# A change to a kernel

A Trainium2 kernel in raw Bass. Each change is traced through the code before it is run; then its result is given, and at the end why.

## The inputs

The reference program's inputs, by name, type and shape:

~~~text
x: float32 [4, 512, 256]
ctx_1024: float32 [4, 512, 256]
g_xattn: float32 [1]
g_ffn: float32 [1]
L0_xattn_Wq: float32 [256, 256]
L0_xattn_bq: float32 [256]
L0_xattn_Wk: float32 [256, 256]
L0_xattn_bk: float32 [256]
L0_xattn_Wv: float32 [256, 256]
L0_xattn_bv: float32 [256]
L0_xattn_Wo: float32 [256, 256]
L0_xattn_bo: float32 [256]
L0_ffn_w_router: float32 [256, 8]
L0_ffn_fc1_w: float32 [8, 256, 512]
L0_ffn_fc2_w: float32 [8, 256, 256]
L0_ffn_gate_w: float32 [256, 512]
L0_ffn_up_w: float32 [256, 512]
L0_ffn_down_w: float32 [512, 256]
~~~

## The kernel

This version passes the check below. Parts that the changes do not touch are left out, as marked.

~~~python
from contextlib import ExitStack
import concourse.bass as bass
from concourse import mybir
P = 128
ALU = mybir.AluOpType
ACT = mybir.ActivationFunctionType
AX = mybir.AxisListType
F32 = mybir.dt.float32
BF16 = mybir.dt.bfloat16
U32 = mybir.dt.uint32
I32 = mybir.dt.int32
def flamingo_layer(nc, x, ctxT, g_xattn, g_ffn, WqT, bq, WkT, bk, WvT, bv, WoT, bo,
                   w_router, fc1_w, fc2_w, gate_w, up_w, down_w, out):
    B, S, D = x.shape
    H = 16
    DK = D // H
    T = B * S
    NT = T // P
    TB = S // P
    DC = D // P
    E = fc1_w.shape[0]
# ... lines 22 to 25 left out
    G = 4
    NG = H // G
    GROUPS = B * NG
    TERMS = 6
    Q_PART = [0, 1, 2, 0, 1, 0]
    K_PART = [0, 0, 0, 1, 1, 2]
# ... lines 32 to 37 stand in the diff
    PASSES = SLOTS // UN
# ... lines 39 to 45 stand in the diff
    slot_x = nc.dram_tensor("slot_x", (ROWS, D), F32, kind="Internal").ap()
    slot_y = nc.dram_tensor("slot_y", (SLOTS * P, D), F32, kind="Internal").ap()
    with ExitStack() as stack:
        def sb(name, shape, dt=F32):
            return stack.enter_context(nc.sbuf_tensor(name, shape, dt))
        def sem(name):
            return stack.enter_context(nc.semaphore(name))
        def sems(name, n):
# ... lines 54 to 59 stand in the diff
        wgate = sb("wgate", [P, DC, ISH])
        wup = sb("wup", [P, DC, ISH])
        wdown = sb("wdown", [P, IC, D])
        fc2 = sb("fc2", [P, IE // P, E, D])
        bias_qk = sb("bias_qk", [P, 2, DC])
        bias_sc = sb("bias_sc", [P, 2, DC])
# ... lines 66 to 69 left out
        X = sb("X", [P, NT, D])
        CH = sb("CH", [P, NT, D])
        ZERO = sb("ZERO", [P, D])
        stats = sb("stats", [P, NT, 6])
        mv = sb("mv", [P, NT, 2])
        var_eps = sb("var_eps", [P, NT])
        rstd = sb("rstd", [P, NT])
        minus_half = sb("minus_half", [P, NT])
# ... lines 78 to 99 stand in the diff
        CTT = R2[:, 0:2048].rearrange("p (s c n) -> p s c n", s=2, c=DC)
        AO = R2[:, 2048:4096].rearrange("p (s n) -> p s n", s=4)
        CTT0 = R1[:, 5120:6144].rearrange("p (c n) -> p c n", c=DC)
        AO0 = R1[:, 4096:5120].rearrange("p (s n) -> p s n", s=2)
        H2T = R1[:, 0:4096].rearrange("p (c n) -> p c n", c=DC)
        SG = R2[:, 4096:5120].rearrange("p (s n) -> p s n", s=2)
        HS = R1[:, 4096:8192].rearrange("p (s c n) -> p s c n", s=2, c=IC)
        XG = R4[:, 0:768].rearrange("p (s d) -> p s d", s=UN)
        XGT = R4[:, 768:1536].rearrange("p (s d) -> p s d", s=UN)
        HE = R4[:, 1536:2304].rearrange("p (s d) -> p s d", s=UN)
        HET = R4[:, 2304:3072].rearrange("p (s d) -> p s d", s=UN)
        SE = R2[:, 5120:5888].rearrange("p (s d) -> p s d", s=UN)
        YE = R2[:, 5888:6656].rearrange("p (s d) -> p s d", s=UN)
        NGA = 8
        GA = R3[:, 0:2 * NGA * D].rearrange("p (s k d) -> p s k d", s=NGA, k=2)
        FO = R3[:, 4096:4096 + NGA * D].rearrange("p (s d) -> p s d", s=NGA)
        LG = sb("LG", [P, NT, E])
        mx8 = sb("mx8", [P, NT, 8])
        ix8 = sb("ix8", [P, NT, 8], U32)
        ixf = sb("ixf", [P, NT, 2])
        io8 = sb("io8", [P, E])
        io16 = sb("io16", [P, NT])
        io40 = sb("io40", [P, SLOTS])
        ecap = sb("ecap", [P, E])
        OH = sb("OH", [P, NT, 2, E])
        OHS = sb("OHS", [P, NT, E])
        PRE = sb("PRE", [P, NT + 1, E])
        RK = sb("RK", [P, TB, E])
        PM = sb("PM", [P, NT, 2, E])
        posf = sb("posf", [P, NT, 2])
        pos = sb("pos", [P, NT, 2], U32)
        back = sb("back", [P, NT, 2])
        pos_y = sb("pos_y", [P, NT, 2], U32)
        cnt_gt = sb("cnt_gt", [P, E, NT])
# ... lines 134 to 142 left out
        sc = sb("sc", [P, 4, NT])
        scg = sb("scg", [P, 2, NT])
        w_in = {n: sem(f"w_in_{n}") for n in ("q", "k", "v", "o", "router", "shared", "fc1", "fc2", "bias", "small")}
        x_in = sems("x_in", B)
        ct_in = sems("ct_in", 2)
        const_ready, consts = sem("const_ready"), sem("consts")
        scaled = sem("scaled")
# ... lines 150 to 157 stand in the diff
        kones = sem("kones")
        smax_done, max_ready = sem("smax_done"), sem("max_ready")
        mt_done, m1_ready, m2_ready = sem("mt_done"), sem("m1_ready"), sem("m2_ready")
        m_in = sems("m_in", 2)
        st_done, exp_done, pv_done, ot_ready = sem("st_done"), sem("exp_done"), sem("pv_done"), sem("ot_ready")
        ot_t, rden_ready, ctx_ready = sem("ot_t"), sem("rden_ready"), sem("ctx_ready")
        ct_t, ctt_ready, wo_done, ao_ready, x1_ready = (sem(n) for n in ("ct_t", "ctt_ready", "wo_done", "ao_ready", "x1_ready"))
        h2_ready, h2_t, h2t_ready, lg_done, lg_ready = (sem(n) for n in ("h2_ready", "h2_t", "h2t_ready", "lg_done", "lg_ready"))
        dve_route, chosen, ranked, placed = sem("dve_route"), sem("chosen"), sem("ranked"), sem("placed")
        counted, table_ready, gap_ready, exp_sc = sem("counted"), sem("table_ready"), sem("gap_ready"), sem("exp_sc")
        pos_y_ready = sem("pos_y_ready")
        zero_ready, zero_out, padded, scattered = sem("zero_ready"), sem("zero_out"), sem("padded"), sem("scattered")
        gu_done, silu_ready, hs_ready, down_done, base_ready = (sem(n) for n in ("gu_done", "silu_ready", "hs_ready", "down_done", "base_ready"))
        xg_in = sems("xg_in", UN)
        xg_t, xgt_ready, h1_done, se_ready, he_ready, he1 = (sem(n) for n in ("xg_t", "xgt_ready", "h1_done", "se_ready", "he_ready", "he1"))
        he_t, het_ready, y_done, y_ready = (sem(n) for n in ("he_t", "het_ready", "y_done", "y_ready"))
        y_out = sems("y_out", UN)
        ga_in = sems("ga_in", 2 * NGA)
        fo1, fo_ready = sem("fo1"), sem("fo_ready")
        fo_out = sems("fo_out", NGA)
        block = stack.enter_context(nc.Block())
        def wait(eng, s, n):
            if not isinstance(n, int) or n > 0:
                eng.wait_ge(s, n)
# ... lines 182 to 190 left out
        EARLY = 4 * G
        def smax_schedule(i, kt):
            s = 4 * i + 6 + kt
            return s if s < GROUPS * G else None
        OUT_AT = TB + 1
        M2_AT = 2 * TB + 2
# ... lines 197 to 202 stand in the diff
            return c if b else 4 + c
        def wo_bank(b, h):
            return 2 + h if b else 4 + h
        @block.sync
        def _(sp):
            sp.dma_start(CT[:, 0, :, :], ctxT[:, 0:S].rearrange("(c p) n -> p c n", p=P)).then_inc(ct_in[0], 16)
            sp.dma_start(W["v"][:, :, :], WvT.rearrange("(c p) n -> p c n", p=P)).then_inc(w_in["v"], 16)
            sp.dma_start(W["k"][:, :, :], WkT.rearrange("(c p) n -> p c n", p=P)).then_inc(w_in["k"], 16)
            sp.dma_start(W["q"][:, :, :], WqT.rearrange("(c p) n -> p c n", p=P)).then_inc(w_in["q"], 16)
            sp.dma_start(CT[:, 1, :, :], ctxT[:, S:2 * S].rearrange("(c p) n -> p c n", p=P)).then_inc(ct_in[1], 16)
            for b in range(2, B):
# ... lines 214 to 243 stand in the diff
                    sp.dma_start(QS[i % NG][KS + part:KS + part + 1, :, :].rearrange("p h n -> p (h n)"),
                                 mparts[:, i % 2, part, :]).then_inc(m_in[i % 2], 16)
            store_parts(0)
            parts_stored(0)
# ... lines 248 to 256 left out
            for i in range(GROUPS):
                if i + 3 < GROUPS:
                    load_group(i + 3)
                if i + 1 < GROUPS:
                    load_max(i + 1)
                if i == 1:
                    for t_, src in ((wgate, gate_w), (wup, up_w), (wdown, down_w)):
                        sp.dma_start(t_[:, :, :], src.rearrange("(c p) n -> p c n", p=P)).then_inc(w_in["shared"], 16)
# ... lines 265 to 273 left out
                if i == 2 + E // 2:
                    sp.wait_ge(zero_ready, 1)
                    sp.dma_start(slot_x[E * CAP:ROWS, :].rearrange("(n p) d -> p n d", p=P),
                                 ZERO[:, :].unsqueeze(1).to_broadcast([P, SPARE, D])).then_inc(zero_out, 16)
            pad_row = [sp.alloc_register(f"pad_row_{e}") for e in range(E)]
            load_row = [sp.alloc_register(f"load_row_{u}") for u in range(UN)]
            def rows_at(register, last):
                return bass.ds(sp.snap(register, min_val=0, max_val=last), P)
# ... lines 282 to 289 left out
            sp.wait_ge(scattered, 16 * 2 * NT)
            for u in range(UN):
                sp.dma_start(XG[:, u, :], slot_x[rows_at(load_row[u], ROWS - P), :]).then_inc(xg_in[u], 16)
            def slot_dmas(it, u, first, last):
                j = it * UN + u
                if not last:
# ... lines 296 to 306 left out
            for t in range(NT):
                b, q = divmod(t, TB)
                sp.wait_ge(fo_ready, t + 1)
                sp.dma_start(out[b, q * P:(q + 1) * P, :], FO[:, t % NGA, :]).then_inc(fo_out[t % NGA], 16)
            for n in range(NGA):
                sp.wait_ge(fo_out[n], 16 * (NT // NGA))
        @block.gpsimd
        def _(pool):
            nc.gpsimd.memset(ident[:, :], 0.0).then_inc(const_ready, 1)
            nc.gpsimd.memset(before[:, :], 1.0).then_inc(const_ready, 1)
            nc.gpsimd.memset(ones[:, :], 1.0).then_inc(consts, 1)
            nc.gpsimd.memset(minus_half[:, :], -0.5).then_inc(consts, 1)
            nc.gpsimd.memset(ZERO[:, :], 0.0).then_inc(zero_ready, 1)
            pool.wait_ge(const_ready, 2)
            nc.gpsimd.affine_select(out=ident[:, :], in_=ident[:, :], compare_op=ALU.not_equal, fill=1.0, base=0,
                                    pattern=[[-1, P]], channel_multiplier=1).then_inc(consts, 1)
            nc.gpsimd.affine_select(out=before[:, :], in_=before[:, :], compare_op=ALU.is_gt, fill=0.0, base=0,
                                    pattern=[[1, P]], channel_multiplier=-1).then_inc(consts, 1)
            nc.gpsimd.iota(io8[:, :], [[1, E]], base=0, channel_multiplier=0,
                           allow_small_or_imprecise_dtypes=True).then_inc(consts, 1)
            nc.gpsimd.iota(io16[:, :], [[P, NT]], base=0, channel_multiplier=0,
                           allow_small_or_imprecise_dtypes=True).then_inc(consts, 1)
            nc.gpsimd.iota(io40[:, :], [[1, SLOTS]], base=0, channel_multiplier=0,
                           allow_small_or_imprecise_dtypes=True).then_inc(consts, 1)
# ... lines 331 to 337 stand in the diff
                sl = slice(b * TB, (b + 1) * TB)
                nc.gpsimd.tensor_tensor(rstd[:, sl], var_eps[:, sl], minus_half[:, sl], ALU.pow).then_inc(ln_rstd, 1)
            for g in range(NG):
                pool.wait_ge(kones, g) if g else pool.wait_ge(ln_rstd, B)
                nc.gpsimd.memset(KST[g][KS:KM, :, :], 1.0).then_inc(kones, 1)
            pool.wait_ge(kones, NG)
# ... lines 344 to 347 left out
            def scatter(b):
                pool.wait_ge(placed, b + 1)
                for t in range(b * TB, (b + 1) * TB):
                    for k in range(2):
                        nc.gpsimd.indirect_dma_start(slot_x, bass.IndirectOffsetOnAxis(ap=pos[:, t, k:k + 1], axis=0),
                                                     CH[:, t, :], None).then_inc(scattered, 16)
# ... lines 354 to 362 left out
            for t in range(NT):
# ... lines 364 to 370 left out
        def _(act):
            act.dma_start(X[:, 0:TB, :], x[0].rearrange("(t p) d -> p t d", p=P)).then_inc(x_in[0], 16)
            for t_, src in ((bias_qk[:, 0, :], bq), (bias_qk[:, 1, :], bk), (bv_row[:, :], bv.partition_broadcast(P))):
                act.dma_start(t_, src).then_inc(w_in["bias"], 16)
            act.dma_start(X[:, TB:2 * TB, :], x[1].rearrange("(t p) d -> p t d", p=P)).then_inc(x_in[1], 16)
            for t_, src in ((gates[:, 0:1], g_xattn), (gates[:, 1:2], g_ffn), (bo_row[:, :], bo)):
                act.dma_start(t_, src.partition_broadcast(P)).then_inc(w_in["small"], 16)
            act.wait_ge(w_in["bias"], 48)
            nc.scalar.activation(bias_sc[:, 0, :], bias_qk[:, 0, :], ACT.Copy, scale=0.25).then_inc(scaled, 1)
            nc.scalar.activation(bias_sc[:, 1, :], bias_qk[:, 1, :], ACT.Copy).then_inc(scaled, 1)
            act.wait_ge(scaled, 2)
            def xnt_copy(b):
                if b >= 2:
                    act.wait_ge(qk_done, 4 * (b - 1))
# ... lines 385 to 409 stand in the diff
                act.wait_ge(mt_done, i + 1)
                if i >= 2:
                    act.wait_ge(m_in[i % 2], 32 * (i // 2))
                nc.scalar.copy(mparts[:, i % 2, 0, :], PS[0:G * TB, 7, 0:P]).then_inc(m1_ready, 1)
            def out_copy(i):
                act.wait_ge(pv_done, TB * (i + 1))
                if i >= 2:
                    act.wait_ge(ot_t, i - 1)
                nc.scalar.copy(OT[i % 2], PS[:, 6, :]).then_inc(ot_ready, 1)
            for i in range(GROUPS):
                if i == 0:
                    m_first(0)
                for kt in range(TB):
                    for j in range(G):
# ... lines 424 to 430 stand in the diff
                            m_first(i + 1)
            out_copy(GROUPS - 1)
            def ctt_first(b):
# ... lines 434 to 456 left out
            for b in range(1, BE):
                for c in range(IC):
                    silu(b, c)
                if b == 1:
                    act.wait_ge(gap_ready, 1)
                    nc.scalar.activation(sc[:, 1, :], sc[:, 0, :], ACT.Exp).then_inc(exp_sc, 1)
# ... lines 463 to 467 left out
            def slot_acts(it, u, first, last):
                j = it * UN + u
                act.wait_ge(h1_done, j + 1)
                wait(act, he_ready, j - UN + 1)
                nc.scalar.activation(SE[:, u, :], PS[:, 1 + u, 0:IE], ACT.Silu).then_inc(se_ready, 1)
                if not (last and u == UN - 1):
# ... lines 474 to 483 left out
        def _(dve):
            def layernorm(b, n0):
                sl = slice(b * TB, (b + 1) * TB)
                for t in range(TB):
                    nc.vector.bn_stats(stats[:, b * TB + t, :], X[:, b * TB + t, :]).then_inc(ln_stats, 1)
                dve.wait_ge(ln_stats, 4 * (n0 + b + 1))
                for t in range(TB):
                    nc.vector.bn_aggr(mv[:, b * TB + t, :], stats[:, b * TB + t, :]).then_inc(ln_mv, 1)
                dve.wait_ge(ln_mv, 4 * (n0 + b + 1))
                nc.vector.tensor_scalar(var_eps[:, sl], mv[:, sl, 1], EPS, None, ALU.add).then_inc(ln_ve, 1)
            def normalise(b, n0, dst, ready):
                dve.wait_ge(ln_rstd, n0 + b + 1)
                for t in range(TB):
                    tt = b * TB + t
                    nc.vector.tensor_scalar(dst(t), X[:, tt, :], mv[:, tt, 0:1], rstd[:, tt:tt + 1],
                                            ALU.subtract, ALU.mult).then_inc(ready, 1)
            def one_max(n):
                s, qt = divmod(n, TB)
                i, j = divmod(s, G)
# ... lines 503 to 509 stand in the diff
                if b >= 3:
# ... lines 511 to 557 stand in the diff
            def m_second(i):
                dve.wait_ge(m1_ready, i + 1)
                nc.vector.tensor_tensor(mparts[:, i % 2, 1, :], PS[0:G * TB, 7, 0:P], mparts[:, i % 2, 0, :],
                                        ALU.subtract).then_inc(m2_ready, 1)
# ... lines 562 to 577 stand in the diff
            def ctt_second(b):
                dve.wait_ge(ct_t, 2 * b + 2)
                if b >= 2:
# ... lines 581 to 585 left out
            def residual(b):
                for h in range(2):
# ... lines 588 to 592 left out
                    nc.vector.tensor_tensor(ao(n).rearrange("p (t d) -> p t d", t=2),
                                            PS[:, wo_bank(b, h), :].rearrange("p (t d) -> p t d", t=2),
                                            bo_row[:, :].unsqueeze(1).to_broadcast([P, 2, D]), ALU.add).then_inc(ao_ready, 1)
                    dve.wait_ge(ao_ready, n + 1)
                    nc.vector.scalar_tensor_tensor(out=X[:, tt, :], in0=ao(n).rearrange("p (t d) -> p t d", t=2),
                                                   scalar=tg[:, 0:1], in1=X[:, tt, :], op0=ALU.mult, op1=ALU.add)\
                        .then_inc(x1_ready, 1)
            def statistics(b):
                dve.wait_ge(x1_ready, 2 * b + 2)
                layernorm(b, B)
# ... lines 603 to 605 left out
            for n in range(EARLY, 6 * TB):
                one_max(n)
            for i in range(GROUPS):
                for kt in range(TB):
                    s = smax_schedule(i, kt)
                    for qt in range(TB):
                        if s is not None:
                            one_max(TB * s + qt)
                        if i:
# ... lines 615 to 630 stand in the diff
            def logits(b):
                dve.wait_ge(lg_done, b + 1)
                nc.vector.tensor_copy(LG[:, b * TB:(b + 1) * TB, :],
                                      PS[:, 6, 0:TB * E].rearrange("p (t e) -> p t e", t=TB)).then_inc(lg_ready, 1)
            def hidden(b, c):
# ... lines 636 to 639 left out
                nc.vector.tensor_tensor(HS[:, b % 2, c, :], SG[:, n % 2, :], PS[:, 2 * (n % 2) + 1, :], ALU.mult)\
                    .then_inc(hs_ready, 1)
            def shared_out(b, h):
                dve.wait_ge(down_done, 2 * b + h + 1)
                tt = slice(b * TB + 2 * h, b * TB + 2 * h + 2)
                nc.vector.scalar_tensor_tensor(out=X[:, tt, :], in0=PS[:, 6 + h, :].rearrange("p (t d) -> p t d", t=2),
                                               scalar=tg[:, 1:2], in1=X[:, tt, :], op0=ALU.mult, op1=ALU.add)\
# ... lines 647 to 657 left out
            def choose(b):
# ... lines 659 to 664 left out
                step(nc.vector.tensor_tensor(OH[:, sl, :, :], io8[:, :].unsqueeze(1).unsqueeze(1).to_broadcast([P, TB, 2, E]),
                                             ixf[:, sl, :].unsqueeze(3).to_broadcast([P, TB, 2, E]), ALU.is_equal))
                step(nc.vector.tensor_tensor(OHS[:, sl, :], OH[:, sl, 0, :], OH[:, sl, 1, :], ALU.add))
                for t in tiles:
                    ins = nc.vector.tensor_tensor(PRE[:, t + 1, :], PRE[:, t, :], OHS[:, t, :], ALU.add)
# ... lines 670 to 674 left out
            def place(b):
                sl = slice(b * TB, (b + 1) * TB)
                dve.wait_ge(ranked, b + 1)
                step(nc.vector.tensor_tensor(RK[:, :, :], PS[:, 7, b * TB * E:(b + 1) * TB * E].rearrange("p (t e) -> p t e", t=TB),
                                             ecap[:, :].unsqueeze(1).to_broadcast([P, TB, E]), ALU.add))
# ... lines 680 to 684 left out
            def tabulate():
# ... lines 686 to 689 left out
                nc.vector.tensor_tensor(pad[:, :], PS[0:1, 7, NT * E:(NT + 1) * E], ecap[0:1, :], ALU.add).then_inc(table_ready, 1)
                step(nc.vector.tensor_reduce(tl[:, 0, :], cnt_gt[:, :, :], AX.X, ALU.add))
                src = 0
                for n, d in enumerate((1, 2, 4)):
# ... lines 694 to 696 left out
                    src = to
# ... lines 698 to 704 left out
                nc.vector.scalar_tensor_tensor(out=row[:, :], in0=io40[0:1, :], scalar=float(P), in1=rowf[:, :],
                                               op0=ALU.mult, op1=ALU.add).then_inc(table_ready, 1)
                nc.vector.tensor_scalar(eid[:, :], eidf[:, :], float(E - 1), None, ALU.min).then_inc(table_ready, 1)
            def place_results():
# ... lines 709 to 714 left out
                nc.vector.tensor_tensor(pos_y[:, :, :], posf[:, :, :], back[:, :, :], ALU.add).then_inc(pos_y_ready, 1)
            dve.wait_ge(consts, 9)
# ... lines 717 to 738 left out
            nc.vector.tensor_tensor(sc[:, 0, :], mx8[:, :, 1], mx8[:, :, 0], ALU.subtract).then_inc(gap_ready, 1)
# ... lines 740 to 758 left out
            def slot_result(it, u):
                dve.wait_ge(y_done, it * UN + u + 1)
                wait(dve, y_out[u], it * 16)
                nc.vector.tensor_copy(YE[:, u, :], PS[:, 5 + u, 0:D]).then_inc(y_ready, 1)
            def slot_products(it, u, first, last):
                j = it * UN + u
                dve.wait_ge(se_ready, j + 1)
                wait(dve, he_t, j - UN + 1)
                nc.vector.tensor_tensor(HE[:, u, :], SE[:, u, :], PS[:, 1 + u, IE:I2], ALU.mult).then_inc(he_ready, 1)
                if u == UN - 1:
                    slot_result(it, 0)
                elif not first:
# ... lines 771 to 774 left out
            def combine(t):
# ... lines 776 to 779 left out
                nc.vector.scalar_tensor_tensor(out=X[:, t, :], in0=GA[:, n, 0, :], scalar=scg[:, 0, t:t + 1],
                                               in1=X[:, t, :], op0=ALU.mult, op1=ALU.add).then_inc(fo1, 1)
# ... lines 782 to 784 left out
                nc.vector.scalar_tensor_tensor(out=FO[:, n, :], in0=GA[:, n, 1, :], scalar=scg[:, 1, t:t + 1],
                                               in1=X[:, t, :], op0=ALU.mult, op1=ALU.add).then_inc(fo_ready, 1)
            done = iter(range(NT))
# ... lines 788 to 800 left out
        def _(pe):
            mm = nc.tensor.matmul
            pe.wait_ge(consts, 3)
            def rows_transpose(b):
                for c in range(DC):
                    pe.wait_ge(xn_ready, TB * (b + 1))
                    if b:
                        pe.wait_ge(xnt_ready, 2 * b)
                    for t in range(TB):
                        last = nc.tensor.transpose(PS[:, c, t * P:(t + 1) * P], XN[:, b % 2, t, c * P:(c + 1) * P], ident[:, :])
                    last.then_inc(xt_done, 1)
            def scores_for_max(n):
                s, qt = divmod(n, TB)
# ... lines 814 to 823 stand in the diff
                if b >= 3:
# ... lines 825 to 888 stand in the diff
                        pe.wait_ge(exp_done, G * TB * GROUPS)
                        pe.wait_ge(ctt_ready, 2 * b)
                    for t in range(TB):
                        last = nc.tensor.transpose(PS[:, ctt_bank(b, c), t * P:(t + 1) * P], CH[:, b * TB + t, c * P:(c + 1) * P], ident[:, :])
                    last.then_inc(ct_t, 1)
            def out_projection(b):
                pe.wait_ge(w_in["o"], 16)
                pe.wait_ge(ctt_ready, 2 * (b + 1))
                for t in range(TB):
                    if b:
                        pe.wait_ge(ao_ready, 2 * (b - 1) + t // 2 + 1)
                    for c in range(DC):
                        last = mm(PS[:, wo_bank(b, t // 2), (t % 2) * D:(t % 2 + 1) * D], ctt(b, c)[:, t * P:(t + 1) * P],
                                  W["o"][:, c, :], start=(c == 0), stop=(c == DC - 1))
                    if t % 2:
                        last.then_inc(wo_done, 1)
            for n in early:
                scores_for_max(n)
# ... lines 907 to 913 stand in the diff
                if i < NG:
# ... lines 915 to 923 stand in the diff
                    mx = [lambda n=TB * s + qt: scores_for_max(n) for qt in range(TB)] if s is not None else \
                        [lambda: None] * TB
                    scores(kt, 0)
                    scores(kt, 1)
                    mx[0]()
                    scores(kt, 2)
                    mx[1]()
                    if kt:
                        values(i, kt - 1)
                    elif i:
                        values(i - 1, TB - 1)
                    if kt == 1 and i:
                        out_transpose(i - 1)
                    mx[2]()
                    if kt == 2 and i + 1 < GROUPS:
                        max_transpose(i + 1)
                    scores(kt, 3)
                    mx[3]()
                    if i == GROUPS - 1 and kt == 1:
                        ctx_transpose(0)
                    if i == GROUPS - 1 and kt == 3:
                        out_projection(0)
            values(GROUPS - 1, TB - 1)
            out_transpose(GROUPS - 1)
            def h2_transpose(b):
                for c in range(DC):
# ... lines 950 to 953 left out
                    for t in range(TB):
                        last = nc.tensor.transpose(PS[:, 4 + c, t * P:(t + 1) * P], CH[:, b * TB + t, c * P:(c + 1) * P], ident[:, :])
                    last.then_inc(h2_t, 1)
            def router(b):
# ... lines 958 to 961 left out
                for t in range(TB):
                    for c in range(DC):
                        last = mm(PS[:, 6, t * E:(t + 1) * E], H2T[:, c, b * S + t * P:b * S + (t + 1) * P], wr[:, c, :],
                                  start=(c == 0), stop=(c == DC - 1))
                last.then_inc(lg_done, 1)
            def gate_up(b, c):
# ... lines 968 to 974 left out
                for k, w in enumerate((wgate, wup)):
                    for d in range(DC):
                        last = mm(PS[:, 2 * (n % 2) + k, :], w[:, d, c * P:(c + 1) * P], H2T[:, d, b * S:(b + 1) * S],
                                  start=(d == 0), stop=(d == DC - 1))
                last.then_inc(gu_done, 1)
            def down(b):
# ... lines 981 to 983 left out
                for t in range(TB):
                    if b:
                        pe.wait_ge(base_ready, 2 * (b - 1) + t // 2 + 1)
                    for c in range(IC):
                        last = mm(PS[:, 6 + t // 2, (t % 2) * D:(t % 2 + 1) * D], HS[:, b % 2, c, t * P:(t + 1) * P],
                                  wdown[:, c, :], start=(c == 0), stop=(c == IC - 1))
                    if t % 2:
                        last.then_inc(down_done, 1)
            def rank(b):
                sl = slice(b * TB, (b + 1) * TB)
                at = PS[:, 7, b * TB * E:(b + 1) * TB * E]
                pe.wait_ge(ctx_ready, TB * GROUPS)
                pe.wait_ge(chosen, b + 1)
                if b:
                    pe.wait_ge(placed, b)
                mm(at, before[:, :], OHS[:, sl, :].rearrange("p t e -> p (t e)"), start=True, stop=False)
                mm(at, ones[:, :], PRE[:, sl, :].rearrange("p t e -> p (t e)"), start=False, stop=True).then_inc(ranked, 1)
            def count():
                pe.wait_ge(placed, B)
                mm(PS[:, 7, NT * E:(NT + 1) * E], ones[:, :], PRE[:, NT, :], start=True, stop=True).then_inc(counted, 1)
            pe.wait_ge(consts, 9)
# ... lines 1005 to 1041 left out
            def transpose_rows(it, u):
                pe.wait_ge(xg_in[u], (it + 1) * 16)
                wait(pe, xgt_ready, it * UN + u)
                for c in range(DC):
                    last = nc.tensor.transpose(PS[:, 0, c * P:(c + 1) * P], XG[:, u, c * P:(c + 1) * P], ident[:, :])
                last.then_inc(xg_t, 1)
            def transpose_hidden(j, u):
                pe.wait_ge(he_ready, j + 1)
                wait(pe, het_ready, j)
                for c in range(IE // P):
                    last = nc.tensor.transpose(PS[:, 4, c * P:(c + 1) * P], HE[:, u, c * P:(c + 1) * P], ident[:, :])
                last.then_inc(he_t, 1)
            def second_product(j, u):
                e = expert_of(expert2[u])
                pe.wait_ge(het_ready, j + 1)
                wait(pe, y_ready, j - UN + 1)
                for c in range(IE // P):
                    last = mm(PS[:, 5 + u, 0:D], HET[:, u, c * P:(c + 1) * P], fc2[:, c, e, :],
                              start=(c == 0), stop=(c == IE // P - 1))
                last.then_inc(y_done, 1)
            def slot_matmuls(it, u, first, last):
# ... lines 1063 to 1065 left out
                wait(pe, he_ready, j - UN + 1)
# ... lines 1067 to 1101 left out
def kernel(**inputs):
# ... lines 1103 to 1106 left out
    B, S, D = a['x'].shape
# ... lines 1108 to 1126 left out
~~~

## The check

Each version is built for the chip and then run in the instruction-level simulator with its race detector on. The run must end, and the outputs must be finite and agree with the reference within bounds. A version can fail by a data race, a semaphore race, a deadlock, NaN or inf, wrong values, a read of memory that it has not written, or a refusal by the build. The simulator fills memory that was never written with NaN and refuses most reads of bytes that still belong to an earlier tile.

## Change 1, to the kernel above

~~~diff
--- before.py
+++ after.py
@@ -32,6 +32,8 @@
     KS = TERMS * DK
     KM = KS + 2
     VW = 2 * DK
+    VS = DK + 1
+    VROW = (H - 1) * VS + VW
     SLOTS = (2 * T + E * (P - 1)) // P
     UN = 3
     assert SLOTS % UN == 0
@@ -39,7 +41,6 @@
     EPS = 1e-5
     q_scr = nc.dram_tensor("q_parts", (B, 3, D, S), BF16, kind="Internal").ap()
     k_scr = nc.dram_tensor("k_parts", (B, 3, D, S), BF16, kind="Internal").ap()
-    v_scr = nc.dram_tensor("v_rows", (B, TB, P, H * VW), F32, kind="Internal").ap()
     CAP = T + P
     SPARE = SLOTS - 2 * T // P
     ROWS = E * CAP + SPARE * P
@@ -54,6 +55,7 @@
             return [sem(f"{name}{i}") for i in range(n)]
         ident = sb("ident", [P, P])
         before = sb("before", [P, P])
+        less = sb("less", [P, 2, P], BF16)
         ones = sb("ones", [P, P])
         W = {n: sb(f"w_{n}", [P, DC, D]) for n in "qkvo"}
         wr = sb("wr", [P, DC, E])
@@ -78,22 +80,19 @@
         R1 = sb("R1", [P, 8192])
         R2 = sb("R2", [P, 8192])
         R3 = sb("R3", [P, 8192])
-        R4 = sb("R4", [P, 3072])
+        R4 = sb("R4", [P, NT * VROW + 1024])
         PS = stack.enter_context(nc.psum_tensor("PS", [P, 8, 512], F32))
         fc1 = R3[:, :].rearrange("p (c e n) -> p c e n", c=DC, e=E)
         XN = R2[:, 0:2048].rearrange("p (s t d) -> p s t d", s=2, t=TB)
         XNT = R2[:, 2048:4096].rearrange("p (s c n) -> p s c n", s=2, c=DC)
         CT = R2[:, 4096:6144].rearrange("p (s c n) -> p s c n", s=2, c=DC)
-        QF = R2[:, 6144:8192].rearrange("p (j n) -> p j n", j=4)
-        VA = R3[:, 0:4096].rearrange("p (s t w) -> p s t w", s=2, t=TB)
-        RQ = R3[:, 4096:5120].rearrange("p (j n) -> p j n", j=2)
         QP = R3[:, 5120:8192].bitcast(BF16).rearrange("p (j a n) -> p j a n", j=4, a=3)
         QS = [R1[:, 1024 * g:1024 * (g + 1)].bitcast(BF16).rearrange("p (h n) -> p h n", h=G) for g in range(NG)]
         KST = [R1[:, 4096 + 1024 * g:4096 + 1024 * (g + 1)].bitcast(BF16).rearrange("p (h n) -> p h n", h=G)
                for g in range(NG)]
         PT = R2[:, :].rearrange("p (k h n) -> p k h n", k=TB, h=G)
-        VG = [R4[:, 512 * g:512 * (g + 1)].rearrange("p (k w) -> p k w", k=TB) for g in range(NG)]
-        OT = [R4[:, 2048 + 512 * i:2048 + 512 * (i + 1)] for i in range(2)]
+        VA = R4[:, 0:NT * VROW].rearrange("p (t w) -> p t w", t=NT)
+        OT = [R4[:, NT * VROW + 512 * i:NT * VROW + 512 * (i + 1)] for i in range(2)]
         nmax = sb("nmax", [P, 2, G * TB])
         mparts = sb("mparts", [G * TB, 2, 2, P], BF16)
         rden = sb("rden", [P, 2, TB, G])
@@ -150,8 +149,10 @@
         ln_stats, ln_mv, ln_ve, ln_rstd = sem("ln_stats"), sem("ln_mv"), sem("ln_ve"), sem("ln_rstd")
         xn_ready, xt_done, xnt_ready = sem("xn_ready"), sem("xt_done"), sem("xnt_ready")
         qk_done, v_done = sem("qk_done"), sem("v_done")
-        qf_ready, q1_ready, qr_ready, q2_ready, q3_ready = (sem(n) for n in ("qf_ready", "q1_ready", "qr_ready", "q2_ready", "q3_ready"))
-        qp_out, va_out = sems("qp_out", 4), sems("va_out", 2)
+        less_ready = sem("less_ready")
+        q1_ready, q2_ready, q3_ready = (sem(n) for n in ("q1_ready", "q2_ready", "q3_ready"))
+        less1_done, less2_done = sem("less1_done"), sem("less2_done")
+        qp_out = sems("qp_out", 4)
         va_ready = sem("va_ready")
         va_ones = sem("va_ones")
         ld_group = sems("ld_group", NG)
@@ -197,6 +198,10 @@
         BE = B - 2
         COMBINED = ((0, 1, 2, 2), (2, 2, 2, 0))
         AHEAD = 2
+        def qk_bank(b, j):
+            return 2 + j if b < B - 1 or j < 2 else j - 2
+        def smax_bank(n):
+            return 4 + n % 2 if n < EARLY else 3 + n % 3
         def ctt(b, c):
             return CTT[:, b % 2, c, :] if b else CTT0[:, c, :]
         def ctt_bank(b, c):
@@ -214,30 +219,24 @@
                 sp.dma_start(X[:, b * TB:(b + 1) * TB, :], x[b].rearrange("(t p) d -> p t d", p=P)).then_inc(x_in[b], 16)
             sp.dma_start(W["o"][:, :, :], WoT.rearrange("(c p) n -> p c n", p=P)).then_inc(w_in["o"], 16)
             def store_parts(b):
-                sp.wait_ge(va_ready, TB * (b + 1))
-                sp.dma_start(v_scr[b].rearrange("t p w -> p t w"), VA[:, b % 2, :, :]).then_inc(va_out[b % 2], 16)
                 for j in range(4):
                     dst = k_scr if j < 2 else q_scr
-                    sp.wait_ge(q1_ready, 4 * b + j + 1)
                     sp.wait_ge(q3_ready, 4 * b + j + 1)
                     sp.dma_start(dst[b, :, (j % 2) * P:(j % 2 + 1) * P, :].rearrange("a p n -> p a n"), QP[:, j, :, :])\
                       .then_inc(qp_out[j], 16)
             def parts_stored(b):
                 for j in range(4):
                     sp.wait_ge(qp_out[j], 16 * (b + 1))
-                sp.wait_ge(va_out[b % 2], 16 * (b // 2 + 1))
             def load_group(i):
                 b, g = divmod(i, NG)
                 if i >= NG:
-                    sp.wait_ge(pv_done, TB * (i - NG + 1))
+                    sp.wait_ge(st_done, G * TB * (i - NG + 1))
                 rows = slice(g * G * DK, (g + 1) * G * DK)
                 for t in range(TERMS):
                     sp.dma_start(QS[g][t * DK:(t + 1) * DK, :, :],
                                  q_scr[b, Q_PART[t], rows, :].rearrange("(h d) n -> d h n", h=G)).then_inc(ld_group[g], 16)
                     sp.dma_start(KST[g][t * DK:(t + 1) * DK, :, :],
                                  k_scr[b, K_PART[t], rows, :].rearrange("(h d) n -> d h n", h=G)).then_inc(ld_group[g], 16)
-                sp.dma_start(VG[g][:, :, :], v_scr[b, :, :, g * G * VW:(g + 1) * G * VW].rearrange("t p w -> p t w"))\
-                  .then_inc(ld_group[g], 16)
             def load_max(i):
                 for part, s in ((0, m1_ready), (1, m2_ready)):
                     sp.wait_ge(s, i + 1)
@@ -331,7 +330,10 @@
             nc.gpsimd.iota(ecap[:, :], [[CAP, E]], base=0, channel_multiplier=0,
                            allow_small_or_imprecise_dtypes=True).then_inc(consts, 1)
             nc.gpsimd.memset(PRE[:, 0, :], 0.0).then_inc(consts, 1)
-            nc.gpsimd.memset(VA[:, :, :, :], 1.0).then_inc(va_ones, 1)
+            nc.gpsimd.memset(VA[:, :, :], 1.0).then_inc(va_ones, 1)
+            pool.wait_ge(consts, 3)
+            nc.gpsimd.tensor_scalar(less[:, 0, :], ident[:, :], -1.0, None, ALU.mult).then_inc(less_ready, 1)
+            nc.gpsimd.tensor_scalar(less[:, 1, :], ident[:, :], -4.0, None, ALU.mult).then_inc(less_ready, 1)
             pool.wait_ge(va_ones, 1)
             for b in range(B):
                 pool.wait_ge(ln_ve, b + 1)
@@ -385,25 +387,34 @@
                 for c in range(DC):
                     act.wait_ge(xt_done, 2 * b + c + 1)
                     nc.scalar.copy(XNT[:, b % 2, c, :], PS[:, c, :]).then_inc(xnt_ready, 1)
+            def bias_of(j):
+                return bias_sc[:, 1 - j // 2, j % 2:j % 2 + 1]
+            def scale_of(j):
+                return 1.0 if j < 2 else 0.25
+            def first_part(b, j):
+                act.wait_ge(qk_done, 4 * b + j + 1)
+                if b:
+                    act.wait_ge(qp_out[j], 16 * b)
+                nc.scalar.activation(QP[:, j, 0, :], PS[:, qk_bank(b, j), :], ACT.Identity, bias=bias_of(j),
+                                     scale=scale_of(j)).then_inc(q1_ready, 1)
+            def second_part(b, j):
+                act.wait_ge(less1_done, 4 * b + j + 1)
+                nc.scalar.activation(QP[:, j, 1, :], PS[:, qk_bank(b, j), :], ACT.Identity, bias=bias_of(j),
+                                     scale=scale_of(j)).then_inc(q2_ready, 1)
             for b in range(B):
                 for j in range(4):
                     if j == 1 and b == 0:
                         xnt_copy(0)
                     if j == (2 if b else 3) and b + 1 < B:
                         xnt_copy(b + 1)
-                    act.wait_ge(qk_done, 4 * b + j + 1)
+                    first_part(b, j)
+                    if j:
+                        second_part(b, j - 1)
                     if j == 1 and b + 2 < B:
                         act.wait_ge(v_done, 2 * (b + 1))
                         act.dma_start(CT[:, b % 2, :, :], ctxT[:, (b + 2) * S:(b + 3) * S]
                                       .rearrange("(c p) n -> p c n", p=P)).then_inc(ct_in[b % 2], 16)
-                    if b:
-                        act.wait_ge(qr_ready, 4 * (b - 1) + j + 1)
-                    bias = bias_sc[:, 1 - j // 2, j % 2:j % 2 + 1]
-                    scale = 1.0 if j < 2 else 0.25
-                    nc.scalar.activation(QF[:, j, :], PS[:, 2 + j % 2, :], ACT.Identity, bias=bias, scale=scale).then_inc(qf_ready, 1)
-                    if b:
-                        act.wait_ge(qp_out[j], 16 * b)
-                    nc.scalar.activation(QP[:, j, 0, :], PS[:, 2 + j % 2, :], ACT.Identity, bias=bias, scale=scale).then_inc(q1_ready, 1)
+                second_part(b, 3)
             act.wait_ge(w_in["small"], 48)
             nc.scalar.activation(tg[:, :], gates[:, :], ACT.Tanh).then_inc(scaled, 1)
             def m_first(i):
@@ -424,7 +435,7 @@
                         act.wait_ge(st_done, G * (TB * i + kt) + j + 1)
                         if i:
                             act.wait_ge(pv_done, TB * (i - 1) + kt + 1)
-                        nc.scalar.activation(PT[:, kt, j, :], PS[:, j, :], ACT.Exp).then_inc(exp_done, 1)
+                        nc.scalar.activation(PT[:, kt, j, :], PS[:, (G * (TB * i + kt) + j) % 3, :], ACT.Exp).then_inc(exp_done, 1)
                         if j == 2 and kt == 0 and i:
                             out_copy(i - 1)
                         if j == 2 and kt == 2 and i + 1 < GROUPS:
@@ -503,7 +514,7 @@
                 dve.wait_ge(smax_done, n + 1)
                 if n % 16 == 0 and i >= 2:
                     dve.wait_ge(mt_done, i - 1)
-                nc.vector.tensor_reduce(nmax[:, i % 2, j * TB + qt:j * TB + qt + 1], PS[:, 4 + n % 2, :], AX.X,
+                nc.vector.tensor_reduce(nmax[:, i % 2, j * TB + qt:j * TB + qt + 1], PS[:, smax_bank(n), :], AX.X,
                                         ALU.max, negate=True).then_inc(max_ready, 1)
             early = iter(range(EARLY))
             def early_max(b):
@@ -511,47 +522,43 @@
                     n = next(early, None)
                     if n is not None:
                         one_max(n)
+            def third_part(b, j):
+                dve.wait_ge(less2_done, 4 * b + j + 1)
+                nc.vector.tensor_scalar(QP[:, j, 2, :], PS[:, qk_bank(b, j), :], 1.0 if j < 2 else 0.25,
+                                        bias_sc[:, 1 - j // 2, j % 2:j % 2 + 1], ALU.mult, ALU.add).then_inc(q3_ready, 1)
             dve.wait_ge(x_in[0], 16)
             layernorm(0, 0)
             dve.wait_ge(w_in["bias"], 48)
+            dve.wait_ge(scaled, 2)
             dve.wait_ge(va_ones, 1)
             for b in range(B):
-                s = b % 2
                 if 0 < b < B - 1:
                     dve.wait_ge(xt_done, 2 * b)
                     normalise(b + 1, 0, lambda t: XN[:, (b + 1) % 2, t, :], xn_ready)
-                if b >= 2:
-                    dve.wait_ge(va_out[s], 16 * (b // 2))
                 for t in range(TB):
+                    if b and t in (1, 2):
+                        third_part(b - 1, t + 1)
                     dve.wait_ge(v_done, 2 * b + t // 2 + 1)
                     nc.vector.tensor_tensor(
-                        VA[:, s, t, :].rearrange("p (h w) -> p h w", w=VW)[:, :, 0:DK],
+                        VA[:, b * TB + t, 0:H * VS].rearrange("p (h w) -> p h w", w=VS)[:, :, 0:DK],
                         PS[:, 6 + t // 2, (t % 2) * D:(t % 2 + 1) * D].rearrange("p (h w) -> p h w", w=DK),
                         bv_row[:, :].rearrange("p (h w) -> p h w", w=DK), ALU.add).then_inc(va_ready, 1)
-                    early_max(b)
+                    if t >= 2:
+                        early_max(b)
                 if b == 0:
                     normalise(0, 0, lambda t: XN[:, 0, t, :], xn_ready)
-                for j in range(4):
-                    n = 4 * b + j
-                    if j == 1 and b == 0:
-                        dve.wait_ge(x_in[1], 16)
-                        layernorm(1, 0)
-                        normalise(1, 0, lambda t: XN[:, 1, t, :], xn_ready)
-                    dve.wait_ge(qf_ready, n + 1)
-                    dve.wait_ge(q1_ready, n + 1)
-                    if n >= 2:
-                        dve.wait_ge(q3_ready, n - 1)
-                    nc.vector.tensor_tensor(RQ[:, n % 2, :], QF[:, j, :], QP[:, j, 0, :], ALU.subtract).then_inc(qr_ready, 1)
-                    dve.wait_ge(qr_ready, n + 1)
-                    if b:
-                        dve.wait_ge(qp_out[j], 16 * b)
-                    nc.vector.tensor_copy(QP[:, j, 1, :], RQ[:, n % 2, :]).then_inc(q2_ready, 1)
-                    early_max(b)
-                    dve.wait_ge(q2_ready, n + 1)
-                    nc.vector.tensor_tensor(QP[:, j, 2, :], RQ[:, n % 2, :], QP[:, j, 1, :], ALU.subtract).then_inc(q3_ready, 1)
+                    dve.wait_ge(x_in[1], 16)
+                    layernorm(1, 0)
+                    normalise(1, 0, lambda t: XN[:, 1, t, :], xn_ready)
                 if b + 2 < B:
                     dve.wait_ge(x_in[b + 2], 16)
                     layernorm(b + 2, 0)
+                early_max(b)
+                third_part(b, 0)
+                early_max(b)
+                third_part(b, 1)
+            for j in (2, 3):
+                third_part(B - 1, j)
             def head_max(s):
                 for qt in range(TB):
                     one_max(TB * s + qt)
@@ -562,16 +569,16 @@
             def denominators(i):
                 dve.wait_ge(ot_t, i + 1)
                 if i >= 2:
-                    dve.wait_ge(ctx_ready, TB * (i - 1))
+                    dve.wait_ge(ctx_ready, i - 1)
                 o = PS[:, 7, :].rearrange("p (q h w) -> p q h w", q=TB, h=G)
                 nc.vector.reciprocal(rden[:, i % 2, :, :], o[:, :, :, DK]).then_inc(rden_ready, 1)
-            def head_out(i, qt):
+            def head_out(i):
                 b, g = divmod(i, NG)
                 dve.wait_ge(rden_ready, i + 1)
-                o = PS[:, 7, qt * P:(qt + 1) * P].rearrange("p (h w) -> p h w", h=G)
+                o = PS[:, 7, :].rearrange("p (q h w) -> p q h w", q=TB, h=G)
                 nc.vector.tensor_tensor(
-                    CH[:, b * TB + qt, g * G * DK:(g + 1) * G * DK].rearrange("p (h w) -> p h w", h=G),
-                    o[:, :, 0:DK], rden[:, i % 2, qt, :].unsqueeze(2).to_broadcast([P, G, DK]),
+                    CH[:, b * TB:(b + 1) * TB, g * G * DK:(g + 1) * G * DK].rearrange("p q (h w) -> p q h w", h=G),
+                    o[:, :, :, 0:DK], rden[:, i % 2, :, :].unsqueeze(3).to_broadcast([P, TB, G, DK]),
                     ALU.mult).then_inc(ctx_ready, 1)
             dve.wait_ge(w_in["small"], 48)
             dve.wait_ge(scaled, 3)
@@ -615,16 +622,15 @@
                             n = TB * kt + qt - OUT_AT
                             if n == 0:
                                 denominators(i - 1)
-                            elif 0 < n <= TB:
-                                head_out(i - 1, n - 1)
+                            elif n == 1:
+                                head_out(i - 1)
                         if TB * kt + qt == M2_AT and i + 1 < GROUPS:
                             m_second(i + 1)
             ctt_second(0)
             residual(0)
             statistics(0)
             denominators(GROUPS - 1)
-            for qt in range(TB):
-                head_out(GROUPS - 1, qt)
+            head_out(GROUPS - 1)
             def h2t_second(b):
                 dve.wait_ge(h2_t, 2 * b + 2)
                 nc.vector.tensor_copy(H2T[:, 1, b * S:(b + 1) * S], PS[:, 5, :]).then_inc(h2t_ready, 1)
@@ -814,10 +820,14 @@
                 i, j = divmod(s, G)
                 b, g = divmod(i, NG)
                 if j == 0 and qt == 0:
-                    pe.wait_ge(ld_group[g], 16 * (2 * TERMS + 1) * (b + 1))
-                if n >= 2:
+                    pe.wait_ge(ld_group[g], 16 * 2 * TERMS * (b + 1))
+                if n < 2:
+                    pe.wait_ge(q3_ready, 4 * (B - 1))
+                if 2 <= n < EARLY:
                     pe.wait_ge(max_ready, n - 1)
-                mm(PS[:, 4 + n % 2, :], QS[g][0:KS, j, qt * P:(qt + 1) * P], KST[g][0:KS, j, :],
+                if n >= EARLY:
+                    pe.wait_ge(max_ready, max(n - 2, EARLY))
+                mm(PS[:, smax_bank(n), :], QS[g][0:KS, j, qt * P:(qt + 1) * P], KST[g][0:KS, j, :],
                    start=True, stop=True).then_inc(smax_done, 1)
             early = iter(range(EARLY))
             def early_scores(b):
@@ -825,64 +835,84 @@
                     n = next(early, None)
                     if n is not None:
                         scores_for_max(n)
+            def less_first(b, j):
+                pe.wait_ge(q1_ready, 4 * b + j + 1)
+                mm(PS[:, qk_bank(b, j), :], less[:, j // 2, :], QP[:, j, 0, :], start=False, stop=True, skip_group_check=True).then_inc(less1_done, 1)
+            def less_second(b, j):
+                pe.wait_ge(q2_ready, 4 * b + j + 1)
+                mm(PS[:, qk_bank(b, j), :], less[:, j // 2, :], QP[:, j, 1, :], start=False, stop=True, skip_group_check=True).then_inc(less2_done, 1)
+            pe.wait_ge(less_ready, 2)
             for b in range(B):
                 s = b % 2
                 pe.wait_ge(w_in["v"], 16)
                 pe.wait_ge(ct_in[s], 16 * (b // 2 + 1))
                 for t in range(TB):
                     if b:
-                        pe.wait_ge(va_ready, TB * b)
+                        pe.wait_ge(va_ready, TB * (b - 1) + 2 * (t // 2) + 2)
                     for c in range(DC):
                         last = mm(PS[:, 6 + t // 2, (t % 2) * D:(t % 2 + 1) * D], CT[:, s, c, t * P:(t + 1) * P],
                                   W["v"][:, c, :], start=(c == 0), stop=(c == DC - 1))
                     if t % 2:
                         last.then_inc(v_done, 1)
-                    early_scores(b)
+                    if b and t == 0:
+                        less_first(b - 1, 3)
+                        less_second(b - 1, 2)
+                    if b and t == 1:
+                        less_second(b - 1, 3)
+                    if t >= 2:
+                        early_scores(b)
                 for j in range(4):
-                    n = 4 * b + j
                     if j == 1 and b == 0:
                         rows_transpose(0)
                     if j == (2 if b else 3) and b + 1 < B:
                         rows_transpose(b + 1)
                     if j == 2:
                         pe.wait_ge(xnt_ready, 2 * (b + 1))
-                    if n >= 2:
-                        pe.wait_ge(q1_ready, n - 1)
+                    if b:
+                        pe.wait_ge(q3_ready, 4 * (b - 1) + j + 1)
                     pe.wait_ge(w_in["k" if j < 2 else "q"], 16)
                     w, src = (W["k"], CT) if j < 2 else (W["q"], XNT)
                     for c in range(DC):
-                        last = mm(PS[:, 2 + j % 2, :], w[:, c, (j % 2) * P:(j % 2 + 1) * P], src[:, s, c, :],
+                        last = mm(PS[:, qk_bank(b, j), :], w[:, c, (j % 2) * P:(j % 2 + 1) * P], src[:, s, c, :],
                                   start=(c == 0), stop=(c == DC - 1))
                     last.then_inc(qk_done, 1)
-                    early_scores(b)
+                    if j:
+                        less_first(b, j - 1)
+                    if j >= 2:
+                        less_second(b, j - 2)
+                    if 1 <= j <= 2:
+                        early_scores(b)
+            less_first(B - 1, 3)
+            less_second(B - 1, 2)
+            less_second(B - 1, 3)
             def max_transpose(i):
                 pe.wait_ge(max_ready, TB * G * (i + 1))
                 if i == 0:
                     pe.wait_ge(va_ready, TB * B)
                 if i >= 2:
-                    pe.wait_ge(ctx_ready, TB * (i - 1))
+                    pe.wait_ge(ctx_ready, i - 1)
                 nc.tensor.transpose(PS[0:G * TB, 7, 0:P], nmax[:, i % 2, :], ident[:, :]).then_inc(mt_done, 1)
             def values(i, kt):
-                g = i % NG
+                b, g = divmod(i, NG)
                 pe.wait_ge(exp_done, G * (TB * i + kt + 1))
                 if kt == 0 and i:
                     pe.wait_ge(ot_ready, i)
                 if kt == 0 and i == 0:
                     pe.wait_ge(va_ready, TB * B)
                 for j in range(G):
-                    last = mm(PS[32 * j:32 * j + VW, 6, :], VG[g][:, kt, j * VW:(j + 1) * VW], PT[:, kt, j, :],
+                    last = mm(PS[32 * j:32 * j + VW, 6, :], VA[:, b * TB + kt, (g * G + j) * VS:(g * G + j) * VS + VW], PT[:, kt, j, :],
                               start=(kt == 0), stop=(kt == TB - 1), tile_position=(0, 32 * j))
                 last.then_inc(pv_done, 1)
             def out_transpose(i):
                 pe.wait_ge(ot_ready, i + 1)
                 pe.wait_ge(m2_ready, min(i + 2, GROUPS))
-                wait(pe, ctx_ready, TB * i)
+                wait(pe, ctx_ready, i)
                 for qt in range(TB):
                     last = nc.tensor.transpose(PS[:, 7, qt * P:(qt + 1) * P], OT[i % 2][:, qt * P:(qt + 1) * P], ident[:, :])
                 last.then_inc(ot_t, 1)
             def ctx_transpose(b):
                 for c in range(DC):
-                    pe.wait_ge(ctx_ready, TB * NG * (b + 1))
+                    pe.wait_ge(ctx_ready, NG * (b + 1))
                     if b == 0:
                         pe.wait_ge(max_ready, G * TB * GROUPS)
                     else:
@@ -907,7 +937,7 @@
             max_transpose(0)
             for n in range(EARLY, 6 * TB):
                 scores_for_max(n)
-            pe.wait_ge(q1_ready, 4 * B)
+            pe.wait_ge(q3_ready, 4 * B)
             for i in range(GROUPS):
                 b, g = divmod(i, NG)
                 pe.wait_ge(m_in[i % 2], 32 * (i // 2 + 1))
@@ -915,9 +945,9 @@
                     pe.wait_ge(kones, g + 1)
                 def scores(kt, j):
                     n = G * (TB * i + kt) + j
-                    if n >= G:
-                        pe.wait_ge(exp_done, n - G + 1)
-                    mm(PS[:, j, :], KST[g][0:KM, j, kt * P:(kt + 1) * P], QS[g][0:KM, j, :],
+                    if n >= 3:
+                        pe.wait_ge(exp_done, n - 2)
+                    mm(PS[:, n % 3, :], KST[g][0:KM, j, kt * P:(kt + 1) * P], QS[g][0:KM, j, :],
                        start=True, stop=True).then_inc(st_done, 1)
                 for kt in range(TB):
                     s = smax_schedule(i, kt)
~~~

### Trace

1. Hunks in order.
- Constants: VS = 17, VROW = 15*17+32 = 287.
- `v_scr` is removed. `less` [P,2,P] BF16 is added.
- R4 grows to 16*287+1024 = 5616 floats. VA moves there with all 16 token tiles, OT follows it, and QF, RQ and VG go.
- Semaphores: `less_ready`, `less1_done` and `less2_done` come; `qf_ready`, `qr_ready` and `va_out` go.
- New bank functions `qk_bank` and `smax_bank`.
- SP: `store_parts` drops V; `load_group` waits on `st_done`.
- Pool: builds `less`.
- ACT: `first_part` and `second_part`; exp reads bank n%3.
- DVE: `third_part` from PSUM; `early_max` moves; `head_out` becomes one instruction per group.
- PE: `less_first` and `less_second` accumulate into the qk banks; waits on `va_ready`, `q3_ready`, `max_ready` and `ctx_ready` change; `values` reads VA; score banks become n%3.

2. Sizes. H2T gives DC*T = 4096 with DC = 2, so T = 2048, B = 4, S = 512, TB = 4, NG = 4, GROUPS = 16, EARLY = 16. R4 is 22,464 B, 10,176 B more than before, and `less` adds 512 B. The four regions take 120,768 B; the printed and inferable tensors bring the sum to about 204,000 B against about 212,992 B. Some small tensors are left out, but nothing points to an overflow.

3. Is `less` ready and legal? Pool issues ones, minus_half, then ident, each with `then_inc(consts, 1)`, and `pool.wait_ge(consts, 3)` precedes both multiplies. The operands are in SBUF, which GpSimd may use. PE then has `pe.wait_ge(less_ready, 2)`. The values -1 and -4 are exact in bf16.

4. Is the residual arithmetic right? A q bank holds raw r. Part 0 is bf16(0.25*r + bias), and adding -4*p0 leaves 0.25*(r - 4*p0) + bias = 0.25*r + bias - p0. For k the scale is 1 and `less[:, 0]` is -I. `bias_of(j)` picks row 1 for k and row 0, already scaled, for q. `start=False` must add: the Trainium skill's PSUM page states that a matmul without first_mm adds where has_written is set, and the qk matmul has just set those columns. No other projection start lands in that bank before the chain ends, since `pe.wait_ge(q3_ready, 4 * (b - 1) + j + 1)` precedes reuse by the next batch's projection.

5. Do banks collide in the projection? For b < 3, j uses banks 2 to 5. For b = 3 it uses 2, 3, 0, 1. Banks 0 and 1 held the transposes, and `xnt_ready` >= 8 is awaited at j = 2. Early maxima use 4 and 5 during b = 3; n < 2 waits for `q3_ready` >= 12, which is `third_part(2, 3)`, the last reader of bank 5. For V banks, b = 3, t = 0 waits for `va_ready` >= 10 and t = 2 for 12, matching the two reads of bank 6 and of bank 7 at b = 2.

6. Can the interleaving at b = 3 stall? PE runs V t0, `less_first(2,3)` (q1 >= 12), `less_second(2,2)` (q2 >= 11), V t1 with v_done 7, then `less_second(2,3)` (q2 >= 12). ACT issues `second_part(2, 3)` at the end of its b = 2 trip, needing less1 >= 12, which PE supplies after t0. DVE adds t0 after v_done 7, runs `third_part(2,2)` at t = 1 (less2 >= 11) and `third_part(2,3)` at t = 2 (less2 >= 12). PE's early score n = 0 needs q3 >= 12, issued by DVE before its wait for v_done 8. DVE's `one_max(2)` needs PE's j = 1 score, which follows `less_first(3,0)`, and that needs q1 >= 13 from ACT. No cycle arises; b = 0 has no earlier pieces to wait for.

7. Later maxima: n = 16 takes bank 4 after max_ready >= 16; n = 19 takes bank 4 after >= 17, so the read of n = 16 is done. Scores use banks 0 to 2: n = 3 waits `exp_done` >= 1. Before group 0, `q3_ready` >= 16 frees those banks. They are disjoint from 3 to 5.

8. `load_group(4)` waits for `st_done` >= 16, all scores of group 0, and that group's max products precede on PE, whose matmuls complete in program order. The dropped pv wait guarded only VG, now gone. `values` takes 32 columns at stride 17; the largest start is 255, ending at 287 = VROW. The tail was filled with 1.0, and the extra output rows are not read by `head_out`.

9. What does `ctx_ready` count now? Previously `head_out(i, qt)` incremented it four times per group, 64 in total. Now `head_out(i)` has one `.then_inc(ctx_ready, 1)` per group: 15 in the loop for i - 1 = 0 to 14, plus `head_out(GROUPS - 1)`. The total is 16.
The changed waits follow: `denominators` i - 1, `max_transpose` i - 1, `out_transpose` i, and `ctx_transpose` NG*(b+1), at most 16.

10. Is every other wait on it converted? In `rank(b)`, which no hunk touches, stands `pe.wait_ge(ctx_ready, TB * GROUPS)`, that is >= 64. Could another line increment it? The only printed increment is in `head_out`, and 64 was exactly the old total, so the old code had no spare source. The semaphore therefore stops at 16.

11. Consequence: PE blocks at the first rank. `ranked` never reaches 1, so `place(0)` on DVE blocks, `placed` stays 0, Pool's `scatter(0)` blocks, and SP's `sp.wait_ge(scattered, 16 * 2 * NT)` is never met. The calls of `rank` are in left-out lines, but `place` waits for `ranked`, which only `rank` supplies among printed lines, and the routing cannot finish without it.

12. Remaining place: `head_out` reads one PSUM tensor, [P,4,4,16], with `rden` in SBUF, so the operands are legal for VectorE. The next `out_transpose` waits for `ctx_ready` >= i before rewriting bank 7.

13. Weighing: the projection rewrite, banks and space close on printed lines. The stale threshold of 64 against a total of 16 is certain on every schedule and is reached after attention. The forecast is that the run stops with PE waiting on `ctx_ready` in `rank`, before any output is written.

Verdict before the run: it deadlocks (chance of passing: 3 in 100).

### Result

The version deadlocked.

~~~text
DeadlockException: Deadlock detected!
simulate(): machine quiescent with 14 timeline(s) still parked — deadlock:
  The program has branches, so an instruction said to be still to come may never run.
  Core 0: PE is stuck at I-5346 (EventSemaphore, just before kernel.py:1029): ctx_ready (Sem158) is 16 and must be >= 64. Everything found on this core that adds to it has run; DVE I-2874 (TensorTensor, kernel.py:579) is the last in program order.
  Core 0: SP is stuck at I-399 (TensorLoad, kernel.py:283): table_ready (Sem174) is 0 and must be >= 3. DVE I
~~~

## Trying a fix

Step 10 found this fault. The message's `ctx_ready` at 16 against 64 is the wait `TB * GROUPS` in `rank`; the adder it names is `head_out`. SP's `table_ready` line, cut short, likely follows. The wait needs `GROUPS`; no other printed `ctx_ready` wait is stale.

~~~diff
--- before.py
+++ after.py
@@ -1023,5 +1023,5 @@
                 sl = slice(b * TB, (b + 1) * TB)
                 at = PS[:, 7, b * TB * E:(b + 1) * TB * E]
-                pe.wait_ge(ctx_ready, TB * GROUPS)
+                pe.wait_ge(ctx_ready, GROUPS)
                 pe.wait_ge(chosen, b + 1)
                 if b:
~~~

The sixteen `head_out` instructions bring `ctx_ready` to exactly `GROUPS`, so `rank` starts once the last of them has read bank 7, as before the change. The patch adds no instruction and no memory. The risk is a fault in what now runs for the first time, such as XG and its neighbours over the enlarged VA in R4; their loads follow `scattered`, which follows `ranked` and thus all of attention. A left-out line with an old count remains possible. Chance of passing: 88 in 100.

The patched version passed the check.

The run confirms that the threshold alone caused the deadlock and that the later stages, the reuse of R4 included, then pass the check, though the patched version was not run on a chip. The patch cures the fault and gives up nothing of the change. Going back to four `head_out` instructions per group would also satisfy the old threshold, but it would undo the merging, and the waits already rescaled would then pass too early unless they went back as well. "Likely follows" rests on left-out lines.

## Why change 1 failed

The deciding rule is that a wait must ask for no more increments than its producers supply, and it is settled by code and message. Before the change, one `head_out` instruction per query tile really supplied the count that `rank` asked for.

A chip would hang too (not run): the Trainium skill's page on debugging hangs lists unsatisfiable semaphore waits as a cause.

The trace in hindsight. The forecast was right, by the right cause. Step 10 decided it, with the recount in step 9, and both hold. In step 11, SP's `scattered` wait is indeed unmet, but the message parks SP earlier, on `table_ready`; that instruction is in left-out lines. Step 8's "The dropped pv wait guarded only VG" is false: that wait also kept `load_group` from overwriting QS and KST before the scores had read them, which the `st_done` wait now does. Step 2's "about 204,000 B" rests partly on left-out tensors. The failing run settles that the version builds and gets past the projection and attention; the patched version's pass settles the remaining doubts for the simulator only.

To carry over. When a change alters how many increments a semaphore receives, as by merging several incrementing instructions into one, recount the semaphore's new total and check every wait on that semaphore in the whole kernel, including functions that no hunk touches.
